# A change to a kernel

A Trainium2 kernel in Tile. Each change is traced through the code before it is run; then its result is given, and at the end why.

## The reference

~~~python
import numpy as np
import jax
import jax.numpy as jnp
def _softmax(x, axis=-1):
    return jax.nn.softmax(x, axis=axis)
def _gelu(x):
    return jax.nn.gelu(x, approximate=True)
def _silu(x):
    return jax.nn.silu(x)
def _sigmoid(x):
    return jax.nn.sigmoid(x)
def _layernorm(x, axis=-1, eps=1e-05):
    m = jnp.mean(x, axis=axis, keepdims=True)
    v = jnp.var(x, axis=axis, keepdims=True)
    return (x - m) / jnp.sqrt(v + eps)
def _scatter_add(tgt, idx, src, axis=0):
    return tgt.at[idx].add(src)
def _segment_sum(src, seg, n):
    return jax.ops.segment_sum(src, seg, n)
kernel_name = 'mk_prb_d1_jaxref_r4_eb16c9'
def setup_inputs(seed: int=0):
    np.random.seed(seed)
    _w = jnp.asarray
    def _L0_attn_setup():
        import jax, jax.numpy as jnp
        import numpy as np
        D_MODEL = 256
        STATE_DIM = 64
        BATCH = 4
        SEQ_LEN = 1024
        key = jax.random.key(seed)
        k_u, k_B, k_C = jax.random.split(key, 3)
        u = jax.random.normal(k_u, (BATCH, SEQ_LEN, D_MODEL), dtype=jnp.float32)
        log_lambda = jnp.linspace(2.94, 4.6, STATE_DIM, dtype=jnp.float32)
        B_w = jax.random.normal(k_B, (STATE_DIM, D_MODEL), dtype=jnp.float32) / np.sqrt(D_MODEL)
        C_w = jax.random.normal(k_C, (D_MODEL, STATE_DIM), dtype=jnp.float32) / np.sqrt(STATE_DIM)
        D = jnp.ones((D_MODEL,), dtype=jnp.float32)
        return {'u': u, 'log_lambda': log_lambda, 'B_w': B_w, 'C_w': C_w, 'D': D}
    _L0_attn_in = _L0_attn_setup()
    def _L0_ffn_setup():
        import jax, jax.numpy as jnp
        import numpy as np
        B, S, D, E, F = (4, 512, 256, 8, 1024)
        MIN_CAPACITY = 4
        def _make_waff():
            g = D // E
            scale = E / D
            w = np.zeros((E, D), np.float32)
            for i in range(E):
                w[i, i * g:(i + 1) * g] = scale
            return jnp.asarray(w)
        key = jax.random.key(seed)
        ks = jax.random.split(key, 6)
        inputs = jax.random.normal(ks[0], (B, S, D), dtype=jnp.float32)
        W1 = jax.random.normal(ks[1], (E, D, F), dtype=jnp.float32) * (1.0 / np.sqrt(D))
        b1 = jnp.zeros((E, F), dtype=jnp.float32)
        W2 = jax.random.normal(ks[2], (E, F, D), dtype=jnp.float32) * (1.0 / np.sqrt(F))
        b2 = jnp.zeros((E, D), dtype=jnp.float32)
        return {'inputs': inputs, 'waff': _make_waff(), 'W1': W1, 'b1': b1, 'W2': W2, 'b2': b2, 'affinity_threshold': jnp.float32(0.5)}
    _L0_ffn_in = _L0_ffn_setup()
    _d = {'L0_attn_u': _L0_attn_in['u'], 'L0_attn_log_lambda': _L0_attn_in['log_lambda'], 'L0_attn_B_w': _L0_attn_in['B_w'], 'L0_attn_C_w': _L0_attn_in['C_w'], 'L0_attn_D': _L0_attn_in['D'], 'L0_ffn_waff': _L0_ffn_in['waff'], 'L0_ffn_W1': _L0_ffn_in['W1'], 'L0_ffn_b1': _L0_ffn_in['b1'], 'L0_ffn_W2': _L0_ffn_in['W2'], 'L0_ffn_b2': _L0_ffn_in['b2'], 'L0_ffn_affinity_threshold': _L0_ffn_in['affinity_threshold']}
    _x0 = _d['L0_attn_u']
    _d['L0_attn_u'] = jax.random.normal(jax.random.fold_in(jax.random.key(seed), 1), (16, 512, 256), dtype=_x0.dtype)
    del _x0
    return _d
def reference(L0_attn_u, L0_attn_log_lambda, L0_attn_B_w, L0_attn_C_w, L0_attn_D, L0_ffn_waff, L0_ffn_W1, L0_ffn_b1, L0_ffn_W2, L0_ffn_b2, L0_ffn_affinity_threshold):
    def _L0_attn_ref(u, log_lambda, B_w, C_w, D):
        import jax, jax.numpy as jnp
        import numpy as np
        D_MODEL = 256
        STATE_DIM = 64
        BATCH = 4
        SEQ_LEN = 1024
        batch, seq_len, d = u.shape
        Bu = jnp.einsum('bld,nd->bln', u, B_w)
        lam = jax.nn.sigmoid(log_lambda)
        t = jnp.arange(seq_len, dtype=lam.dtype)
        kernel = lam[None, :] ** t[:, None]
        fft_len = 1
        while fft_len < 2 * seq_len:
            fft_len *= 2
        K_hat = jnp.fft.rfft(kernel, n=fft_len, axis=0)
        Bu_hat = jnp.fft.rfft(Bu, n=fft_len, axis=1)
        h_hat = K_hat[None, :, :] * Bu_hat
        h = jnp.fft.irfft(h_hat, n=fft_len, axis=1)[:, :seq_len, :]
        y = jnp.einsum('bln,dn->bld', h, C_w) + D * u
        return y
    def _L0_ffn_ref(inputs, waff, W1, b1, W2, b2, affinity_threshold):
        import jax, jax.numpy as jnp
        import numpy as np
        B, S, D, E, F = (4, 512, 256, 8, 1024)
        MIN_CAPACITY = 4
        def _make_waff():
            g = D // E
            scale = E / D
            w = np.zeros((E, D), np.float32)
            for i in range(E):
                w[i, i * g:(i + 1) * g] = scale
            return jnp.asarray(w)
        num = jnp.einsum('bsd,ed->bse', inputs, waff)
        x_norm = jnp.linalg.norm(inputs, axis=-1, keepdims=True)
        w_norm = jnp.linalg.norm(waff, axis=-1)
        aff = num / (x_norm * w_norm[None, None, :] + 1e-09)
        router_probs = jax.nn.softmax(aff, axis=-1)
        cap = jnp.floor(S * jax.nn.sigmoid(aff.mean() - affinity_threshold)).astype(jnp.int32)
        cap = jnp.minimum(jnp.maximum(cap, MIN_CAPACITY), S)
        tcr = jax.nn.one_hot(jnp.argmax(router_probs, axis=-1), E, dtype=inputs.dtype)
        order = jnp.argsort(-aff, axis=1)
        ranks = jnp.argsort(order, axis=1)
        ecr = (ranks < cap).astype(inputs.dtype)
        dispatch = tcr * ecr
        masks = jnp.moveaxis(dispatch, -1, 0)
        def body(acc, expert):
            W1e, b1e, W2e, b2e, me = expert
            xi = inputs * me[..., None]
            h = jax.nn.gelu(xi @ W1e + b1e, approximate=False)
            return (acc + (h @ W2e + b2e), None)
        out, _ = jax.lax.scan(body, jnp.zeros_like(inputs), (W1, b1, W2, b2, masks))
        return out
    x = L0_attn_u
    xn = _layernorm(x, axis=-1)
    x = x + _L0_attn_ref(xn, L0_attn_log_lambda, L0_attn_B_w, L0_attn_C_w, L0_attn_D) + _L0_ffn_ref(xn, L0_ffn_waff, L0_ffn_W1, L0_ffn_b1, L0_ffn_W2, L0_ffn_b2, L0_ffn_affinity_threshold)
    return x
_drawn_inputs = setup_inputs
def setup_inputs(seed=0):
    import zlib
    import numpy as np
    out = dict(_drawn_inputs(seed))
    spreads = {'L0_attn_D': (1.0, 0.2), 'L0_ffn_b1': (0.0, 0.302), 'L0_ffn_b2': (0.0, 0.1)}
    factors = {}
    for name, (base, spread) in spreads.items():
        noise = np.random.default_rng([zlib.crc32(name.encode()), seed]).standard_normal(out[name].shape)
        drawn = base * np.exp(spread * noise) if base else spread * noise
        out[name] = jnp.asarray(drawn.astype(out[name].dtype))
    for name, factor in factors.items():
        out[name] = (out[name] * factor).astype(out[name].dtype)
    return out
~~~

## The kernel

This version passes the check below. Parts that the changes do not touch are left out, as marked.

~~~python
from contextlib import ExitStack
import concourse.bass as bass
import concourse.tile as tile
from concourse import mybir
from concourse._compat import with_exitstack
from concourse.masks import make_identity
F32 = mybir.dt.float32
BF16 = mybir.dt.bfloat16
I32 = mybir.dt.int32
AF = mybir.ActivationFunctionType
ALU = mybir.AluOpType
AX = mybir.AxisListType
P = 128
B, S, D = 16, 512, 256
NS = 64
NE = 8
NF = 1024
NC = S // P
NT = B * NC
NTOK = B * S
ND = D // P
NFC = NF // P
HB = B // 2
HT = NT // 2
HTOK = NTOK // 2
PAIR = 2 * P
NP1 = 9
NP2 = (NTOK - NP1 * PAIR) // PAIR
NSING = NE
NG2 = NP2 + NSING
NHI1 = 2 * NP1
NHI2 = 2 * NP2 + NSING
WROW = ND * NF + NFC * D + NFC
NST = 4
ROW = NST + D
FAR = 16384.0
BIG = 8192.0
LN_EPS = 1e-5
AFF_EPS = 1e-9
MIN_CAPACITY = 4.0
CH = 8
# ... lines 42 to 57 left out
):
    nc = tc.nc
    PSUM = bass.MemoryType.PSUM
    dram = ctx.enter_context(tc.tile_pool(name="dram", bufs=1, space=bass.MemoryType.DRAM))
    row_d = dram.tile([NTOK, ROW], F32, name="row_d")
    z_d = dram.tile([NE, D], F32, name="z_d")
    x_rows = x.rearrange("b s d -> (b s) d")
    const = ctx.enter_context(tc.tile_pool(name="const", bufs=1))
    wpool = ctx.enter_context(tc.tile_pool(name="wpool", bufs=3))
    xsp = ctx.enter_context(tc.tile_pool(name="xs", bufs=3))
    hid = ctx.enter_context(tc.tile_pool(name="hid", bufs=2))
    held = ctx.enter_context(tc.tile_pool(name="held", bufs=NP1))
    ps_x = ctx.enter_context(tc.tile_pool(name="ps_x", bufs=1, space=PSUM))
    ps_h = ctx.enter_context(tc.tile_pool(name="ps_h", bufs=2, space=PSUM))
    ps_o = ctx.enter_context(tc.tile_pool(name="ps_o", bufs=1, space=PSUM))
    front_pools = ExitStack()
    fcon = front_pools.enter_context(tc.tile_pool(name="fcon", bufs=1))
    ident = const.tile([P, P], F32, name="ident")
    make_identity(nc, ident)
    ones = const.tile([P, P], F32, name="ones")
    nc.gpsimd.memset(ones, 1.0)
    wcat = fcon.tile([P, ND, NS + NE], F32, name="wcat")
    cw_sb = fcon.tile([P, D], F32, name="cw_sb")
    d_sb = const.tile([P, D], F32, name="d_sb")
    lam = const.tile([P, 1], F32, name="lam")
    thr_sb = const.tile([P, 1], F32, name="thr_sb")
    b1_sb = const.tile([P, NE, NFC], F32, name="b1_sb")
    b2_sb = const.tile([NE, D], F32, name="b2_sb")
# ... lines 86 to 94 left out
    def iota(pattern, name, mult=0, base=0, dt=F32):
        t = const.tile([P] + [n for _, n in pattern], dt, name=name)
        nc.gpsimd.iota(t, pattern, base=base, channel_multiplier=mult, allow_small_or_imprecise_dtypes=True)
        return t
# ... lines 99 to 101 left out
    ones_s = const.tile([P, S], F32, name="ones_s")
    nc.vector.memset(ones_s, 1.0)
    lam_all = fcon.tile([P, S], F32, name="lam_all")
    nc.vector.tensor_scalar(lam_all, ones_s, lam, None, ALU.mult)
    wide = fcon.tile([P, 2, ND, P], F32, name="wide")
    nc.vector.memset(wide, 0.0)
    wmean = fcon.tile([P, NS + NE], F32, name="wmean")
    wn = const.tile([P, NE], F32, name="wn")
    with tc.tile_pool(name="ps_w", bufs=1, space=PSUM) as ps_w:
        pw = ps_w.tile([P, 2, NS + NE], F32, name="pw")
        for dc in range(ND):
            nc.tensor.matmul(out=pw[:, 0, :], lhsT=ones, rhs=wcat[:, dc, :], start=(dc == 0), stop=(dc == ND - 1))
        nc.vector.tensor_scalar(wmean, pw[:, 0, :], -1.0 / D, None, ALU.mult)
        for dc in range(ND):
            nc.vector.tensor_add(wide[:, 0, dc, 0 : NS + NE], wcat[:, dc, :], wmean)
            nc.vector.tensor_add(wide[:, 1, dc, NS : 2 * NS], wcat[:, dc, :NS], wmean[:, :NS])
            nc.vector.tensor_add(wide[:, 1, dc, 0:NE], wcat[:, dc, NS:], wmean[:, NS:])
        wsq = fcon.tile([P, ND, NE], F32, name="wsq")
# ... lines 120 to 122 left out
        wss = const.tile([P, NE], F32, name="wss")
        nc.vector.tensor_copy(wss, pw[:, 1, :NE])
        wr = const.tile([P, NE], F32, name="wr")
        nc.scalar.activation(wn, wss, AF.Sqrt)
        nc.vector.tensor_scalar_max(wr, wn, 1e-30)
        nc.vector.reciprocal(wr, wr)
        nc.vector.tensor_mul(wr, wr, wss)
        nc.vector.tensor_add(wn, wn, wr)
        nc.vector.tensor_scalar_mul(wn, wn, 0.25 * D**0.5)
# ... lines 132 to 135 left out
    ones_b = const.tile([P, P], BF16, name="ones_b")
    nc.vector.tensor_copy(ones_b, ones)
    tri = const.tile([P, P], BF16, name="tri")
# ... lines 139 to 141 left out
    vals = const.tile([P, 2, HT, 2], BF16, name="vals")
# ... lines 143 to 145 left out
    v_f = const.tile([P, 1], F32, name="v_f")
# ... lines 147 to 150 left out
    for hf in range(2):
        nc.vector.tensor_copy(vals5[:, hf, :, :, 0], u_i.unsqueeze(2).to_broadcast([P, NC, HB]))
        nc.vector.tensor_scalar(vals5[:, hf, :, :, 1], v_t[:, hf, :, :], v_f, None, ALU.add)
    mvr = const.tile([P, B, NC, NST], F32, name="mvr")
    nc.gpsimd.memset(mvr, 0.0)
    numr = const.tile([P, S], F32, name="numr")
    aff = const.tile([P, 2, NC, HB, NE], F32, name="aff")
    disp = const.tile([P, 2, HT, NE], BF16, name="disp")
    rank = const.tile([P, 2, NE, HT], F32, name="rank")
    lo1 = const.tile([P, NT, P], BF16, name="lo1")
    pt1 = const.tile([P, HT, 2, NHI1], BF16, name="pt1")
    lo = const.tile([P, 2, HT], F32, name="lo")
    n1 = const.tile([P, NE], F32, name="n1")
    p1 = const.tile([P, NE], F32, name="p1")
    inv1 = const.tile([P, NHI1], I32, name="inv1")
    inv1n = const.tile([P, NHI1], I32, name="inv1n")
    inv_g = const.tile([P, NHI2], I32, name="inv_g")
    inv_s = const.tile([P, NHI2], I32, name="inv_s")
    gei1 = const.tile([P, NP1], I32, name="gei1")
    gei2 = const.tile([P, NG2], I32, name="gei2")
    mslot1 = const.tile([P, NHI1], F32, name="mslot1")
    mslot2 = const.tile([P, NHI2], F32, name="mslot2")
    call = const.tile([P, D], F32, name="call")
    NQ = B // 2
    xts, x4s, burs, hTs, halfs, prss = {}, {}, {}, {}, {}, {}
    def load(q, xt2=None, x4=None):
        xt2 = xt2 or fin.tile([P, 2, ND, S], F32, name="xt2", bufs=2)
        nc.sync.dma_start(out=xt2, in_=xt[q].rearrange("p (h dc s) -> p h dc s", h=2, dc=ND))
        xts[q] = xt2
        for h in range(2):
            t = x4[h] if x4 else fin.tile([P, NC, D], F32, name="x4", bufs=4)
            nc.sync.dma_start(out=t, in_=x[2 * q + h].rearrange("(p c) d -> p c d", p=P))
            x4s[q, h] = t
    def project(q):
        bur = burs[q] = held.tile([P, S], F32, name="bur", tag="y")
        for h in range(2):
            pb = ps_f.tile([P, S], F32, name="pb", tag="f")
            m = P if h else NS + NE
            for dc in range(ND):
                nc.tensor.matmul(
# ... lines 191 to 198 left out
            npart = fin.tile([P, S], F32, name="npart", bufs=2)
            nc.scalar.copy(npart[nrow : nrow + NE, :], pb[nrow : nrow + NE, :])
            k = 2 * q + h
            queue = nc.gpsimd if q < NQ // 2 else nc.scalar
            queue.dma_start(out=numr[k * NE : (k + 1) * NE, :], in_=npart[nrow : nrow + NE, :])
            nc.scalar.copy(bur[rows, :], pb[rows, :])
    def moments(q):
        for h in range(2):
            st = fin.tile([P, NC, 6], F32, name="st", bufs=2)
            for c in range(NC):
                nc.vector.bn_stats(out=st[:, c, :], in_=x4s[q, h][:, c, :])
            for c in range(NC):
                nc.vector.bn_aggr(out=mvr[:, 2 * q + h, c, 0:2], in_=st[:, c, :])
    def roots(q):
        r2 = fin.tile([P, 2, NC], F32, name="r2", bufs=2)
        r0 = fin.tile([P, 2, NC], F32, name="r0", bufs=2)
        nc.vector.tensor_scalar(
            r2, mvr[:, 2 * q : 2 * q + 2, :, 1], 0.25, 0.25 * LN_EPS, ALU.mult, ALU.add
        )
        nc.scalar.activation(r0, r2, AF.Sqrt)
        halfs[q] = r0, r2
    def inverses(q):
        r0, r2 = halfs[q]
        rs = mvr[:, 2 * q : 2 * q + 2, :, 2]
        r1 = fin.tile([P, 2, NC], F32, name="r1", bufs=2)
        nc.vector.reciprocal(r1, r0)
        nc.vector.tensor_mul(r1, r1, r2)
        nc.vector.tensor_add(r1, r1, r0)
        nc.vector.reciprocal(rs, r1)
    def scaled(q):
        prs = ps_f.tile([P, NC, P], F32, name="prs", tag="f")
        for c in range(NC):
            for h in range(2):
                nc.tensor.matmul(
                    out=prs[h * NS : (h + 1) * NS, c, :],
                    lhsT=mvr[:, 2 * q + h, c, 2:3].to_broadcast([P, NS]),
                    rhs=ident,
                    start=True,
                    stop=True,
                )
        prss[q] = prs
    def recur(q):
        bur = burs[q].rearrange("n (p c) -> n c p", c=NC)
        nc.vector.tensor_mul(bur, bur, prss[q])
        hT = hTs[q] = fin.tile([P, S], F32, name="hT", bufs=2)
        nc.vector.tensor_tensor_scan(
            out=hT, data0=lam_all, data1=burs[q], initial=0.0, op0=ALU.mult, op1=ALU.add
        )
    def outputs(q):
        hTc = hTs[q].rearrange("n (p c) -> n c p", c=NC)
        rows_out = []
        for h in range(2):
            yr = fin.tile([P, NC, ROW], F32, name="yrow", bufs=4)
            nc.scalar.copy(yr[:, :, 0:NST], mvr[:, 2 * q + h, :, :])
            rows_out.append(yr)
        for c2 in range(NC // 2):
            py = [ps_y.tile([P, 2, D], F32, name=f"py{h}") for h in range(2)]
            for k in range(2):
                c = 2 * c2 + k
                for h in range(2):
                    rows = slice(h * NS, (h + 1) * NS)
                    nc.tensor.matmul(
                        out=py[h][:, k, :], lhsT=hTc[rows, c, :], rhs=cw_sb[rows, :], start=True, stop=True
                    )
            for h in range(2):
                nc.scalar.copy(rows_out[h][:, 2 * c2 : 2 * c2 + 2, NST:], py[h])
        for h in range(2):
            b = 2 * q + h
            nc.scalar.dma_start(
                out=row_d[b * S : (b + 1) * S, :].rearrange("(p c) d -> p c d", p=P), in_=rows_out[h]
            )
    def urgent():
        return tc.high_priority()
    def small(pool, name, n=NE):
        return pool.tile([P, n], F32, name=name)
    def shifted(pool, name, v, add, bits):
        i = pool.tile([P, NE], I32, name=f"{name}_i")
        r = small(pool, name)
        nc.vector.tensor_scalar(i, v, float(add), None, ALU.add)
        nc.vector.tensor_single_scalar(i, i, bits, ALU.logical_shift_right)
        nc.vector.tensor_copy(r, i)
        return r
    def summed(pool, name, v):
        r = small(pool, name)
        nc.vector.tensor_tensor_scan(
            out=r, data0=ones_s[:, :NE], data1=v, initial=0.0, op0=ALU.mult, op1=ALU.add
        )
        return r
    def ranks(hf, rt, banks, tags, meanwhile=(None, None, None)):
        shape = [P, NC, HB]
        full = [P, HT, NE]
        def stat(k):
            return mvr[:, hf * HB : (hf + 1) * HB, :, k].rearrange("p b c -> p c b")
        q = rt.tile(shape, F32, name="q")
        nc.vector.tensor_mul(q, stat(1), stat(2))
        nc.vector.tensor_mul(q, q, stat(2))
        xr = rt.tile(shape, F32, name="xr")
        xi = rt.tile(shape, F32, name="xi")
# ... lines 297 to 303 left out
        den = rt.tile(full, F32, name="den", tag="den")
# ... lines 305 to 318 left out
        pn = banks[0].tile([P, NC, HB * NE], F32, name="pn", tag=tags[0])
# ... lines 320 to 328 left out
        best = rt.tile([P, HT], F32, name="best")
        bneg = rt.tile(full, F32, name="bneg", tag="bneg")
# ... lines 331 to 337 left out
        pr = banks[1].tile([P, 2, NE, HT], F32, name="pp", tag=tags[1])
# ... lines 339 to 343 left out
        run = rt.tile([P, NE, HT], F32, name="run")
# ... lines 345 to 352 left out
        ex = rt.tile([P, NE, HT], F32, name="ex")
# ... lines 354 to 359 left out
    def settle(hf, pr, ex, base):
        nc.vector.tensor_add(rank[:, hf], ex, pr[:, 0])
        nc.vector.tensor_tensor(
            rank[:, hf], rank[:, hf], base.unsqueeze(2).to_broadcast([P, NE, HT]), ALU.subtract
        )
    def experts_of(rt, tag, g_e, ge_i, ends):
        for g0, n, end in ends:
            ge = rt.tile([P, n, NE], F32, name=f"ge{tag}{g0}")
            nc.vector.tensor_tensor(
                ge,
                end.unsqueeze(1).to_broadcast([P, n, NE]),
                iota_g[:, :n].unsqueeze(2).to_broadcast([P, n, NE]),
                ALU.is_le,
            )
            nc.vector.tensor_reduce(g_e[:, g0 : g0 + n], ge, AX.X, ALU.add)
        nc.vector.tensor_scalar_min(ge_i, g_e, float(NE - 1))
    def halves(rt, tag, slot, n):
        s_i = rt.tile([P, n], I32, name=f"s_i{tag}")
        hi = rt.tile([P, n], F32, name=f"hi{tag}")
        nc.vector.tensor_copy(s_i, slot)
        nc.vector.tensor_single_scalar(s_i, s_i, 7, ALU.logical_shift_right)
        nc.vector.tensor_copy(hi, s_i)
        return hi
    def low_rows(hf, t0):
        nc.vector.tensor_tensor(
            lo1[:, hf * HT + t0 : hf * HT + t0 + CH, :],
            iota_lo.unsqueeze(1).to_broadcast([P, CH, P]),
            lo[:, hf, t0 : t0 + CH].unsqueeze(2).to_broadcast([P, CH, P]),
            ALU.is_equal,
        )
    def first_routing(rt, meanwhile):
# ... lines 391 to 395 left out
        before = small(rt, "before")
        nc.vector.tensor_sub(before, a_end, avail)
        nc.vector.tensor_scalar(room, before, -1.0, float(NP1), ALU.mult, ALU.add)
        nc.vector.scalar_tensor_tensor(out=p1, in0=room, scalar=0.0, in1=avail, op0=ALU.max, op1=ALU.min)
        g_e = small(rt, "g_e1", NP1)
        experts_of(rt, "a", g_e, gei1, ((0, NP1, a_end),))
        lim = small(rt, "lim1")
        nc.vector.tensor_scalar_mul(lim, p1, float(PAIR))
# ... lines 404 to 407 left out
        slot = rt.tile(shape, F32, name="slot1")
        far = rt.tile(shape, F32, name="far1")
# ... lines 410 to 413 left out
        pos = rt.tile([P, HT], F32, name="pos1")
# ... lines 415 to 419 left out
        eq = rt.tile([P, HT, NHI1], BF16, name="eq1")
# ... lines 421 to 430 left out
        pv = ps_o.tile([P, 2, NHI1], F32, name="pv1", tag="po")
# ... lines 432 to 447 left out
    def second_routing(rt, pt2, ps):
# ... lines 449 to 481 left out
        g_e = small(rt, "g_e2", NG2)
        experts_of(rt, "b", g_e, gei2, ((0, NP2, p_end), (NP2, NSING, s_end)))
        pos = rt.tile([P, 2, HT], F32, name="pos2")
        for hf in range(2):
            shape = [P, NE, HT]
            def over(v):
                return v.unsqueeze(2).to_broadcast(shape)
            slot = rt.tile(shape, F32, name="slot2", tag="den")
            far = rt.tile(shape, F32, name="far2", tag="bneg")
# ... lines 491 to 504 left out
        pv = ps.tile([P, 2, NHI2], F32, name="pv2", tag="m")
        for t0 in range(0, NT, CH):
            ts = slice(t0, t0 + CH)
            eq = rt.tile([P, CH, NHI2], BF16, name="eq2", tag="mp", bufs=2)
# ... lines 509 to 536 left out
    def bias_shares(zp):
        gb = zp.tile([P, NE * (NFC * NE + 1)], F32, name="gb")
        nc.vector.memset(gb, 0.0)
        nc.scalar.activation(
            gb.rearrange("p (e k) -> p e k", e=NE)[:, :, : NFC * NE].rearrange("p e (c m) -> p e c m", m=NE)[:, :, :, 0],
            b1_sb,
            AF.Gelu,
        )
        fold = zp.tile([P, NE], F32, name="fold")
        nc.vector.tensor_add(fold, ident[:, 0:NE], ident[:, 32 : 32 + NE])
        nc.vector.tensor_add(fold, fold, ident[:, 64 : 64 + NE])
        crow = zp.tile([P, D], F32, name="crow")
        nc.vector.memset(crow, 0.0)
        pz = ps_f.tile([P, 2, D], F32, name="pz", tag="f")
        w2 = {}
        def load_w2(i):
            e, c = divmod(4 * i, NFC)
            w2[i] = zp.tile([P, 4, D], F32, name="w2s", bufs=2)
            k = ND * NF + c * D
            nc.sync.dma_start(
                out=w2[i], in_=w[e * P : (e + 1) * P, k : k + 4 * D].rearrange("p (c d) -> p c d", c=4)
            )
        def products(i):
            for c in range(4):
                m = 4 * i + c
                j = m % 3
                e = m // NFC
                nc.tensor.matmul(
                    out=pz[32 * j : 32 * j + NE, 0, :],
                    lhsT=gb[:, m * NE + 0 : (m + 1) * NE],
                    rhs=w2[i][:, c, :],
                    start=(m < 3),
                    stop=(m >= NE * NFC - 3),
                )
        def shares():
            for j in range(3):
                nc.scalar.copy(crow[32 * j : 32 * j + NE, :], pz[32 * j : 32 * j + NE, 0, :])
            pca = ps_f.tile([P, 2, D], F32, name="pca", tag="f")
            nc.tensor.matmul(out=pca[:, 0, :], lhsT=ones, rhs=crow, start=True, stop=False)
            nc.tensor.matmul(out=pca[:, 0, :], lhsT=ones[:NE, :], rhs=b2_sb, start=False, stop=True)
            nc.tensor.matmul(out=pca[:NE, 1, :], lhsT=fold, rhs=crow, start=True, stop=True)
            nc.scalar.copy(call, pca[:, 0, :])
            z8 = zp.tile([NE, D], F32, name="z8")
            nc.scalar.copy(z8, pca[:NE, 1, :])
            nc.scalar.dma_start(out=z_d, in_=z8)
        return load_w2, products, shares
    def gather(t, src, idx):
        nc.gpsimd.indirect_dma_start(
            out=t, out_offset=None, in_=src, in_offset=bass.IndirectOffsetOnAxis(ap=idx, axis=0)
        )
    def expert(g, gei):
        return nc.sync.value_load(gei[0:1, g : g + 1], min_val=0, max_val=NE - 1)
    def weights(e):
        ws = wpool.tile([P, WROW], F32, name="ws", tag="ws")
        nc.sync.dma_start(out=ws, in_=w[bass.ds(e * P, P), :])
        return ws
    def bias_row(e):
        zb = fp.tile([P, D], F32, name="zb", bufs=3)
        nc.sync.dma_start(out=zb, in_=z_d[bass.ds(e, 1), :].to_broadcast([P, D]))
        return zb
    def turned(xn, n, px_pool):
        px = px_pool.tile([P, ND, PAIR], F32, name="px", tag="px")
        for dc in range(ND):
            for s in range(n):
                nc.tensor.transpose(px[:, dc, s * P : (s + 1) * P], xn[:, s, dc * P : (dc + 1) * P], ident)
        xsT = hid.tile([P, ND, PAIR], F32, name="xsT")
        nc.vector.tensor_copy(xsT[:, :, : n * P], px[:, :, : n * P])
        return xsT
    def hidden(ws, xsT, n, po_pool, between):
        nt = n * P
        w1s = ws[:, : ND * NF]
        w2s = ws[:, ND * NF : ND * NF + NFC * D]
        b1s = ws[:, ND * NF + NFC * D :]
        hs = hid.tile([P, NFC, PAIR], F32, name="hs", tag="hs")
        for c2 in range(NFC // 2):
            ph = ps_h.tile([P, 2, PAIR], F32, name="ph", tag="ph")
            for k in range(2):
                c = 2 * c2 + k
                for dc in range(ND):
                    nc.tensor.matmul(
                        out=ph[:, k, :nt],
                        lhsT=w1s[:, dc * NF + c * P : dc * NF + (c + 1) * P],
                        rhs=xsT[:, dc, :nt],
                        start=(dc == 0),
                        stop=(dc == ND - 1),
                    )
            for k in range(2):
                c = 2 * c2 + k
                nc.scalar.activation(hs[:, c, :nt], ph[:, k, :nt], AF.Gelu, bias=b1s[:, c : c + 1])
            between(c2)
        po = po_pool.tile([P, 2, D], F32, name="po", tag="po")
        for s in range(n):
            for c in range(NFC):
                nc.tensor.matmul(
                    out=po[:, s, :],
                    lhsT=hs[:, c, s * P : (s + 1) * P],
                    rhs=w2s[:, c * D : (c + 1) * D],
                    start=(c == 0),
                    stop=(c == NFC - 1),
                )
        return po
    def rows_of(src_x, src_row, inv, k0, n, stats_only=False):
        if stats_only:
            xs = xsp.tile([P, 2, D], F32, name="xs")
            yr = xsp.tile([P, 2, NST], F32, name="st")
        else:
            xs = fp.tile([P, 2, D], F32, name="sums", bufs=7)
            yr = fp.tile([P, 2, ROW], F32, name="yr", bufs=4)
        for s in range(n):
            gather(xs[:, s, :], src_x, inv[:, k0 + s : k0 + s + 1])
        for s in range(n):
            if stats_only:
                gather(
                    yr[:, s, :],
                    src_row.rearrange("t (k n) -> (t k) n", n=NST),
                    inv1n[:, k0 + s : k0 + s + 1],
                )
            else:
                gather(yr[:, s, :], src_row, inv[:, k0 + s : k0 + s + 1])
        return xs, yr
    def normal(xs, st, n):
        xn = xsp.tile([P, 2, D], F32, name="xn", bufs=2)
        for s in range(n):
            nc.vector.tensor_scalar(
                xn[:, s, :], xs[:, s, :], st[:, s, 0:1], st[:, s, 2:3], ALU.subtract, ALU.mult
            )
        return xn
    def rests(xs, yr, xn, n):
        v = fp.tile([P, 2, D], F32, name="v", tag="v")
        def over(t):
            return t.unsqueeze(1).to_broadcast([P, n, D])
        r = xs[:, :n, :]
        nc.vector.tensor_add(r, r, yr[:, :n, NST:])
        nc.vector.tensor_tensor(v[:, :n, :], xn[:, :n, :], over(d_sb), ALU.mult)
        nc.vector.tensor_add(r, r, v[:, :n, :])
        nc.vector.tensor_tensor(r, r, over(call), ALU.add)
    def finish(zb, y, r, inv, mslot, k0, n):
        v = fp.tile([P, 2, D], F32, name="w", tag="v")
        nc.vector.tensor_tensor(
            v[:, :n, :], y[:, :n, :], zb.unsqueeze(1).to_broadcast([P, n, D]), ALU.subtract
        )
        for s in range(n):
            nc.vector.scalar_tensor_tensor(
                out=r[:, s, :], in0=v[:, s, :], scalar=mslot[:, k0 + s : k0 + s + 1], in1=r[:, s, :],
                op0=ALU.mult, op1=ALU.add,
            )
            put = nc.gpsimd.indirect_dma_start(
                out=out,
                out_offset=bass.IndirectOffsetOnAxis(ap=inv[:, k0 + s : k0 + s + 1], axis=0),
                in_=r[:, s, :],
                in_offset=None,
                bounds_check=NTOK - 1,
                oob_is_err=False,
            )
            tc.declare_no_dep(put.ins, group="rows", reason="a token has one slot, and so one writer")
            tc.add_to_no_dep_group("rows", put.ins)
    def capacity(mk, ps):
        cap = small(mk, "cap", 1)
        col = small(mk, "col", 1)
        nc.vector.tensor_reduce(col, aff.rearrange("p h c b e -> p (h c b e)"), AX.X, ALU.add)
        pm = ps.tile([P, 1], F32, name="pm", tag="m")
        with urgent():
            nc.tensor.matmul(out=pm, lhsT=ones, rhs=col, start=True, stop=True)
        nc.vector.tensor_scalar(cap, pm, 1.0 / (NT * P * NE), thr_sb, ALU.mult, ALU.subtract)
        nc.scalar.activation(cap, cap, AF.Exp, scale=-1.0)
        nc.vector.tensor_scalar_add(cap, cap, 1.0)
        nc.vector.reciprocal(cap, cap)
        nc.vector.tensor_scalar_mul(cap, cap, float(S))
        cap_i = mk.tile([P, 1], I32, name="cap_i")
        nc.vector.tensor_copy(cap_i, cap)
        cap_r = small(mk, "cap_r", 1)
        nc.vector.tensor_copy(cap_r, cap_i)
        above = small(mk, "above", 1)
        nc.vector.tensor_tensor(above, cap_r, cap, ALU.is_gt)
        nc.vector.tensor_sub(cap, cap_r, above)
        nc.vector.tensor_scalar(cap, cap, MIN_CAPACITY, float(S), ALU.max, ALU.min)
        return cap
    def capacity_mask(mk, pt2, ps):
        cap = capacity(mk, ps)
        pa = ps.tile([P, S], F32, name="pa", tag="m")
        with urgent():
            for c in range(NC):
                nc.tensor.transpose(pa[:, c * P : (c + 1) * P], affc[:, c, :], ident)
        row = mk.tile([P, S], F32, name="row")
        nc.vector.tensor_copy(row.rearrange("k (p c) -> k c p", c=NC), pa.rearrange("k (c p) -> k c p", c=NC))
        junk = mk.tile([P, S], F32, name="junk")
        cnt = mk.tile([P, 1], F32, name="cnt")
        plus = mk.tile([P, 1], F32, name="plus")
        sgn = mk.tile([P, 1], F32, name="sgn")
        kth = mk.tile([P, 1], F32, name="kth")
        tmp1 = mk.tile([P, 1], F32, name="tmp1")
        nc.vector.tensor_scalar(junk, row, 0.0, None, ALU.is_ge, ALU.add, accum_out=cnt)
        nc.vector.tensor_tensor(plus, cnt, cap, ALU.is_ge)
        nc.vector.tensor_scalar(sgn, plus, 2.0, -1.0, ALU.mult, ALU.add)
        nc.vector.tensor_scalar(tmp1, cap, 2.0, -float(S + 1), ALU.mult, ALU.add)
        nc.vector.tensor_mul(tmp1, tmp1, plus)
        nc.vector.tensor_sub(kth, tmp1, cap)
        nc.vector.tensor_scalar_add(kth, kth, float(S + 1))
        srow = mk.tile([P, S], F32, name="srow", tag="srow")
        nc.vector.tensor_scalar(srow, row, sgn, None, ALU.mult)
        found = mk.tile([P, 1], I32, name="found")
        cand = mk.tile([P, 1], I32, name="cand")
        take = mk.tile([P, 1], I32, name="take")
        nc.vector.memset(found, 0)
        for bit in range(30, -1, -1):
            nc.vector.tensor_single_scalar(cand, found, 1 << bit, ALU.bitwise_or)
            nc.vector.tensor_scalar(
                junk, srow, cand.bitcast(F32), None, ALU.is_ge, ALU.add, accum_out=cnt
            )
            nc.vector.tensor_tensor(take, cnt, kth, ALU.is_ge)
            nc.vector.copy_predicated(found, take, cand)
        least = mk.tile([P, 1], F32, name="least")
        nc.vector.tensor_mul(least, found.bitcast(F32), sgn)
        sel = mk.tile([P, S], F32, name="sel")
        nc.vector.tensor_scalar(sel, row, least, None, ALU.is_gt, ALU.add, accum_out=cnt)
        nc.vector.tensor_sub(tmp1, cap, cnt)
        tie = mk.tile([P, S], F32, name="tie", tag="affc")
        nc.vector.tensor_scalar(tie, row, least, None, ALU.is_equal)
        nc.vector.tensor_tensor_scan(
            out=junk, data0=ones_s, data1=tie, initial=0.0, op0=ALU.mult, op1=ALU.add
        )
        nc.vector.scalar_tensor_tensor(
            out=junk, in0=junk, scalar=tmp1, in1=tie, op0=ALU.is_le, op1=ALU.mult
        )
        nc.vector.tensor_add(sel, sel, junk)
        ps_s = ps.tile([P, S], F32, name="ps_s", tag="m")
        selc = sel.rearrange("k (p c) -> k c p", c=NC)
        with urgent():
            for c in range(NC):
                nc.tensor.transpose(ps_s[:, c * P : (c + 1) * P], selc[:, c, :], ident)
        own = mk.tile([P, 2, NC, HB * NE], F32, name="own", tag="srow")
        nc.vector.tensor_tensor(
            own,
            disp.rearrange("p h (c b) e -> p h c (b e)", c=NC),
            ps_s.rearrange("p (c h k) -> p h c k", c=NC, h=2),
            ALU.mult,
        )
        mtok = mk.tile([P, NT], F32, name="mtok")
        nc.vector.tensor_reduce(mtok, own.rearrange("p h c (b e) -> p (h c b) e", e=NE), AX.X, ALU.add)
        for tag, pt, nt, nhi, mslot in (("1", pt1, HT, NHI1, mslot1), ("2", pt2, NT, NHI2, mslot2)):
            pk = ps.tile([P, nhi], F32, name=f"pk{tag}", tag="m")
            for t0 in range(0, nt, CH):
                ts = slice(t0, t0 + CH)
                mp = mk.tile([P, CH, nhi], BF16, name="mp", tag="mp", bufs=2)
                nc.vector.tensor_tensor(
                    mp, pt[:, ts, 1, :], mtok[:, ts].unsqueeze(2).to_broadcast([P, CH, nhi]), ALU.mult
                )
                with urgent():
                    for t in range(t0, t0 + CH):
                        nc.tensor.matmul(
                            out=pk, lhsT=lo1[:, t, :], rhs=mp[:, t - t0, :], start=(t == 0), stop=(t == nt - 1)
                        )
            nc.vector.tensor_single_scalar(mslot, pk, 0.0, ALU.is_gt)
    PE, DVE, ACT, POOL, SP = (e.engine for e in (nc.tensor, nc.vector, nc.scalar, nc.gpsimd, nc.sync))
    wss = {}
    rows = {}
    def fetch1(g):
        wss[g] = weights(expert(g, gei1))
    def gather1(g):
        if g < NP1:
            rows[g] = rows_of(x_rows, row_d[:HTOK, :], inv1, 2 * g, 2, stats_only=True)
    HQ = NQ // 2
    with front_pools:
        fin = front_pools.enter_context(tc.tile_pool(name="fin", bufs=2))
        rt1 = front_pools.enter_context(tc.tile_pool(name="rt1", bufs=1))
        ps_f = front_pools.enter_context(tc.tile_pool(name="ps_f", bufs=2, space=PSUM))
        ps_y = front_pools.enter_context(tc.tile_pool(name="ps_y", bufs=1, space=PSUM))
        with tc.manual_schedule(engines={PE, DVE, ACT, POOL, SP}):
            for q in range(HQ + 2):
                load(q)
            x_late = wpool.tile([P, WROW], F32, name="x_late", tag="ws")
            late = [
                dict(
                    xt2=hid.tile([P, 2, ND, S], F32, name="xt_late", tag="hs"),
                    x4=[
                        x_late[:, k * NC * D : (k + 1) * NC * D].rearrange("p (c d) -> p c d", c=NC)
                        for k in (2 * j, 2 * j + 1)
                    ],
                )
                for j in range(2)
            ]
            load(HQ + 2, **late[0])
            for q in range(HQ):
                project(q)
                moments(q)
                roots(q)
                if q > 0:
                    scaled(q - 1)
                    recur(q - 1)
                inverses(q)
                if q > 1:
                    outputs(q - 2)
            def meanwhile_roots():
                scaled(HQ - 1)
            def meanwhile_products():
                outputs(HQ - 2)
                project(HQ)
            def meanwhile_ranks():
                recur(HQ - 1)
                outputs(HQ - 1)
                project(HQ + 1)
            routed = first_routing(rt1, (meanwhile_roots, meanwhile_products, meanwhile_ranks)).ins
            fetch1(0)
            load(HQ + 3, **late[1])
            fetch1(1)
            gather1(0)
            gather1(1)
            gather1(2)
        with tc.issue_after(routed):
            for q in range(HQ, NQ):
                if q > HQ + 1:
                    project(q)
                moments(q)
                roots(q)
                inverses(q)
                scaled(q)
                recur(q)
                outputs(q)
    with (
        tc.tile_pool(name="fp", bufs=2) as fp,
        tc.tile_pool(name="pt", bufs=1) as ptp,
        tc.tile_pool(name="mk", bufs=1) as mk,
        tc.tile_pool(name="ps_f2", bufs=1, space=PSUM) as ps_f,
        tc.tile_pool(name="ps_x2", bufs=1, space=PSUM) as ps_x2,
        tc.tile_pool(name="ps_o2", bufs=1, space=PSUM) as ps_o2,
        tc.tile_pool(name="ps_m", bufs=1, space=PSUM) as ps_m,
    ):
        pt2 = ptp.tile([P, NT, 2, NHI2], BF16, name="pt2")
        second_routing(mk, pt2, ps_m)
        affc = mk.tile([P, NC, P], F32, name="affc", tag="affc")
        nc.vector.tensor_copy(
            affc.rearrange("p c (h k) -> p h c k", h=2), aff.rearrange("p h c b e -> p h c (b e)")
        )
        capacity_mask(mk, pt2, ps_m)
        load_w2, products, shares = bias_shares(mk)
        order = list(range(NP1))
        for g in range(NP2):
            order.append(NP1 + g)
            if g % 3 == 1:
                order.append(NP1 + NP2 + g // 3)
        steps = NP1 + NG2
        assert len(order) == steps
        xns, xsTs, zbs = {}, {}, {}
        def span(i):
            g = order[i] - NP1
            return (2 * i, 2) if g < 0 else (2 * g, 2) if g < NP2 else (NP2 + g, 1)
        def gathered(i):
            if i < NP1:
                gather1(i)
            elif i < steps:
                rows[i] = rows_of(x_rows, row_d, inv_g, *span(i))
        def summed_up(i):
            if i < steps:
                n = span(i)[1]
                with urgent():
                    xns[i] = normal(*rows[i], n)
                if i >= NP1:
                    rests(*rows[i], xns[i], n)
        def turn(i):
            if i < steps:
                with urgent():
                    xsTs[i] = turned(xns[i], span(i)[1], (ps_x, ps_x2)[i % 2])
        def fetched(i):
            if i < NP1:
                fetch1(i)
            elif i < steps:
                e = expert(order[i] - NP1, gei2)
                wss[i] = weights(e)
                zbs[i] = bias_row(e)
        AHEAD = 4
        FIRST = 3
        pieces = list(range(NE * NFC // 4))
        held_y = {}
        waiting = None
        done = 0
        with tc.manual_schedule(engines={PE, DVE, POOL, SP}):
            summed_up(0)
            turn(0)
            summed_up(1)
            for i in range(steps):
                fetched(i + 2)
                if i >= NP1:
                    zbs[i] = bias_row(expert(order[i] - NP1, gei2))
                if i > NP1:
                    finish(zbs[i - 1], po, rows[i - 1][0], inv_s, mslot2, *span(i - 1))
                if i + 3 < NP1:
                    gathered(i + 3)
                elif i + 3 == NP1:
                    for k in range(AHEAD):
                        gathered(NP1 + k)
                elif i >= NP1:
                    gathered(i + AHEAD)
                now = [pieces.pop(0) for _ in range(4) if pieces] if FIRST <= i < NP1 else []
                for k in now:
                    load_w2(k)
                def between(c2):
                    if c2 == NFC // 4:
                        turn(i + 1)
                    if c2 < len(now):
                        products(now[c2])
                po = hidden(wss[i], xsTs[i], span(i)[1], (ps_o, ps_o2)[i % 2], between)
                if now and not pieces:
                    shares()
                if i < NP1:
                    held_y[i] = held.tile([P, 2, D], F32, name="y", tag="y")
                    nc.scalar.copy(held_y[i], po)
                summed_up(i + 2)
                if waiting is not None:
                    zb, rows1 = waiting
                    rests(*rows1, normal(*rows1, 2), 2)
                    finish(zb, held_y[done], rows1[0], inv1, mslot1, 2 * done, 2)
                    done += 1
                    waiting = None
                elif i > NP1 and (i - NP1) % 3 == 1 and done < NP1:
                    waiting = (bias_row(expert(done, gei1)), rows_of(x_rows, row_d, inv1, 2 * done, 2))
            finish(zbs[steps - 1], po, rows[steps - 1][0], inv_s, mslot2, *span(steps - 1))
        assert done == NP1 and waiting is None and not pieces
def kernel(**inputs):
    import concourse.bacc as _bacc
    import numpy as _np
    from concourse.bass_utils import run_bass_kernel_spmd as _run
    def flat(name):
        return _np.asarray(inputs[name])
    w1 = flat("L0_ffn_W1").reshape(NE, ND, P, NF).transpose(0, 2, 1, 3).reshape(NE * P, ND * NF)
    w2 = flat("L0_ffn_W2").reshape(NE, NFC, P, D).transpose(0, 2, 1, 3).reshape(NE * P, NFC * D)
    b1 = flat("L0_ffn_b1").reshape(NE, NFC, P)
    u = flat("L0_attn_u")
    given = {
        "x": u,
        "xt": u.reshape(B // 2, 2, S, ND, P).transpose(0, 4, 1, 3, 2).reshape(B // 2, P, 2 * ND * S),
        "log_lambda": flat("L0_attn_log_lambda"),
        "bwT": flat("L0_attn_B_w").T,
        "cwT": flat("L0_attn_C_w").T,
        "dskip": flat("L0_attn_D"),
        "waffT": flat("L0_ffn_waff").T,
        "w": _np.concatenate([w1, w2, b1.transpose(0, 2, 1).reshape(NE * P, NFC)], axis=1),
        "b1": b1.transpose(2, 0, 1).reshape(P, NE * NFC),
        "b2": flat("L0_ffn_b2"),
        "thr": flat("L0_ffn_affinity_threshold").reshape(1),
    }
    nc = _bacc.Bacc("TRN2", target_bir_lowering=False, num_devices=1)
    arrays, args = {}, []
    for name, a in given.items():
        a = _np.ascontiguousarray(a)
        arrays[f"in_{name}_dram"] = a
        args.append(
            nc.dram_tensor(f"in_{name}_dram", a.shape, mybir.dt.from_np(a.dtype), kind="ExternalInput").ap()
        )
    out = nc.dram_tensor("out_0_dram", (NTOK, D), F32, kind="ExternalOutput").ap()
    with tile.TileContext(nc) as tc:
        ssm_moe_kernel(tc, *args, out)
    r = _run(nc, [arrays], core_ids=[0])
    return r.results[0]["out_0_dram"].reshape(B, S, D)
~~~

## The check

Each version is built for the chip and then run in the instruction-level simulator with its race detector on. The run must end, and the outputs must be finite and agree with the reference within bounds. A version can fail by a data race, a semaphore race, a deadlock, NaN or inf, wrong values, a read of memory that it has not written, or a refusal by the build. The simulator fills memory that was never written with NaN and refuses most reads of bytes that still belong to an earlier tile. Tile gives a tile its slot at its first write; tiles of one tag take their slots in the order in which the code first writes them, while other ready work may be reordered; a deadlock over slots is found when the kernel is built. The race detector takes semaphore waits and drains, with what follows from them, as order. Queue order serves between TensorE's matmuls and transposes, except in the row-tile case below; on another engine it does not order a compute instruction's write after an earlier compute instruction's read, whatever the distance. It also counts as data races, when nothing orders them, two engines on one PSUM bank and 32-partition quadrant, reads included; two matmuls from different row tiles of one tiling mode into one bank and quadrant; and two Pool instructions in which different Q7 cores both read or both write the same 16 partitions, the cores being counted from each operand's start partition. A wait on an engine's compute instruction covers its earlier compute instructions. Most reads of SBUF or PSUM bytes last written under another tensor's name are refused, padding included.

## Change 1, to the kernel above

~~~diff
--- before.py
+++ after.py
@@ -853,9 +853,9 @@
                 recur(q)
                 outputs(q)
     with (
-        tc.tile_pool(name="fp", bufs=2) as fp,
-        tc.tile_pool(name="pt", bufs=1) as ptp,
-        tc.tile_pool(name="mk", bufs=1) as mk,
+        tc.tile_pool(name="fp", bufs=2, reuse_waits="tile") as fp,
+        tc.tile_pool(name="pt", bufs=1, reuse_waits="tile") as ptp,
+        tc.tile_pool(name="mk", bufs=1, reuse_waits="tile") as mk,
         tc.tile_pool(name="ps_f2", bufs=1, space=PSUM) as ps_f,
         tc.tile_pool(name="ps_x2", bufs=1, space=PSUM) as ps_x2,
         tc.tile_pool(name="ps_o2", bufs=1, space=PSUM) as ps_o2,
@@ -900,16 +900,15 @@
             if i < NP1:
                 fetch1(i)
             elif i < steps:
-                e = expert(order[i] - NP1, gei2)
-                wss[i] = weights(e)
-                zbs[i] = bias_row(e)
+                wss[i] = weights(expert(order[i] - NP1, gei2))
         AHEAD = 4
-        FIRST = 3
-        pieces = list(range(NE * NFC // 4))
+        pieces = NE * NFC // 4
         held_y = {}
         waiting = None
         done = 0
         with tc.manual_schedule(engines={PE, DVE, POOL, SP}):
+            load_w2(0)
+            load_w2(1)
             summed_up(0)
             turn(0)
             summed_up(1)
@@ -926,16 +925,16 @@
                         gathered(NP1 + k)
                 elif i >= NP1:
                     gathered(i + AHEAD)
-                now = [pieces.pop(0) for _ in range(4) if pieces] if FIRST <= i < NP1 else []
-                for k in now:
-                    load_w2(k)
-                def between(c2):
-                    if c2 == NFC // 4:
+                def between(c2, i=i):
+                    k = 2 * i + c2 - 2
+                    if c2 == 1:
                         turn(i + 1)
-                    if c2 < len(now):
-                        products(now[c2])
+                    elif c2 > 1 and k < pieces:
+                        products(k)
+                        if k + 2 < pieces:
+                            load_w2(k + 2)
                 po = hidden(wss[i], xsTs[i], span(i)[1], (ps_o, ps_o2)[i % 2], between)
-                if now and not pieces:
+                if 2 * i + 2 == pieces:
                     shares()
                 if i < NP1:
                     held_y[i] = held.tile([P, 2, D], F32, name="y", tag="y")
@@ -950,7 +949,7 @@
                 elif i > NP1 and (i - NP1) % 3 == 1 and done < NP1:
                     waiting = (bias_row(expert(done, gei1)), rows_of(x_rows, row_d, inv1, 2 * done, 2))
             finish(zbs[steps - 1], po, rows[steps - 1][0], inv_s, mslot2, *span(steps - 1))
-        assert done == NP1 and waiting is None and not pieces
+        assert done == NP1 and waiting is None
 def kernel(**inputs):
     import concourse.bacc as _bacc
     import numpy as _np
~~~

### Trace

1. The hunks, in order:
   - Pools `fp`, `pt` and `mk` gain `reuse_waits="tile"`. Tags, bufs and shapes stay the same.
   - `fetched(i)` for i >= 9 now only loads weights, and its early `bias_row` is gone.
   - `FIRST` and the list `pieces` go, and `pieces` becomes 16.
   - `load_w2(0)` and `load_w2(1)` open the manual block (SP queue, tag `w2s`, bufs=2).
   - `between` captures i, runs `turn(i + 1)` at c2 == 1 instead of 2, runs `products(2i + c2 - 2)` at c2 = 2 and 3, and then issues `load_w2(k + 2)`.
   - `shares()` runs when 2i + 2 == 16.
   - The final assert drops `not pieces`.

2. Piece coverage. NFC = 8, so c2 runs 0..3.
   - i=0: c2=2 gives k=0 and c2=3 gives k=1.
   - i=3: k=6 and 7.
   - i=7: k=14 and 15.
   - i=8: k=16 and 17, both stopped by `k < pieces`.

   Each of the 16 pieces runs once, in rising order. m therefore runs 0..63, with `start=(m < 3)` on m=0,1,2 and `stop` on 61,62,63. Each of the three column positions (partitions 0, 32, 64) gets one start, and that start is its first matmul. The Trainium skill's PSUM page says `first_mm` clears bits over the bank and the written quadrants only. The three starts lie in different quadrants, so none clears another's sum.

3. Do the `w2s` slots hold? Loads 0 and 1 fill both slots. After `products(0)`, `load_w2(2)` takes slot 0, whose last reader is already in program order, so the tracked release gives SP a wait on PE. The last load is at k=13 (i=6, c2=3), which issues piece 15. k=14 and 15 issue none. Each `w2[k]` is assigned before `products(k)` reads it, so there is no missing key.

4. Can SP and PE wait on each other? SP order at i is: weights for i+2, (for i >= 9) a bias row, then `load_w2(2i+2)` and `load_w2(2i+3)`, and, at the end of a trip that sets `waiting`, a second bias row. `load_w2(2)` waits for PE's `products(0)` at i=0. That needs piece 0, `gb`, `wss[0]` and `xsTs[0]`, and `wss[0]` was fetched in the front. At i=1, PE uses `wss[1]`, also from the front. At i=2 it uses `wss[2]`, issued on SP at the top of i=0, before any load that waits for products. In general `wss[i+2]` precedes the loads that wait on trip i, so every edge points backwards in program order.

5. Can the two opening loads close a cycle through front memory? They may wait for front tiles that held those bytes. The front's remaining work (q = 4..7) needs `load(q)`, and all of those were issued on SP earlier, the last being `load(HQ + 3)`. Front output DMAs ride the ACT queue, and `numr` rides POOL or ACT. Nothing in the front waits for an SP instruction issued after these two, so the wait ends and only costs time.

6. `gb` is now wanted at i=0 rather than i=3. The writers, `memset(gb, 0.0)` and the Gelu over `b1_sb`, are traced by `bias_shares(mk)` before the manual block. Columns: the Gelu lands at 65e + 8c, while the lhsT slice starts at 64e + 8c. The value therefore sits in column e of the slice and the other columns are zeros. The last slice ends at 512, within 520. Part of `bias_shares` is flagged as possibly omitted, but the printed body covers these accesses.

7. Moving `turn(i + 1)` to c2=1. It reads `xns[i + 1]`, set by `summed_up(1)` before trip 0, or by `summed_up(i + 2)` in trip i-1.
   - `xsT` has 2 bufs. `xsTs[i+1]` takes the slot of i-1, last read by `hidden` in the previous trip.
   - `px` alternates `ps_x`/`ps_x2`, and the copy that emptied the older one came two trips earlier.
   - At i=17+ the guard `i < steps` still ends it.

   No wait on a later PE instruction arises.

8. Is `call` ready before `rests`? `shares()` now comes at the end of trip i=7, where before it was i=6. The first `rests` outside the held groups is in `summed_up(9)`, called in trip 7 by `summed_up(i + 2)`. The line order is `hidden`, `shares()`, the `held_y` copy, then `summed_up(i + 2)`. The write of `call` is therefore traced first and DVE waits for ACT. This has no spare trip, but it is right. `shares()` needs PE and ACT only, and neither waits there for `rests(9)`.

9. Is `z_d` written before it is read? Its DMA is in `shares()` at i=7. With the early `bias_row` removed, the first reader is `zbs[i] = bias_row(...)` at i=9. Had the old row remained in `fetched(9)` at i=7, it would have preceded the write. Its removal closes that.

10. `zbs` keys and slots. `zbs[9]` is set at i=9, and `finish(zbs[9], ...)` runs at i=10. The last, `zbs[steps-1]`, is set in the last trip. With 3 bufs around a waiting group: zb(10), W, zb(11), then zb(12) takes zb(10)'s slot, freed by `finish` in trip 11. zb(13) takes W's slot, finished at the end of trip 11. At most three rows are live, so there is no slot deadlock.

11. PSUM tag `f` in `ps_f2`, bufs=1. `pz` stays live through trips 0..7. `pca` is first written after the three copies out of `pz`, and the wait runs PE after ACT. No other printed tile in the second phase takes tag `f`. Hidden and output matmuls sit in other pools and so in other banks.

12. `reuse_waits="tile"`. The name suggests that a tile in a reused region waits for the earlier tiles it overlaps, instead of for the whole region. Either way the bytes need a wait on their previous users, and the printed tiles are written before they are read. A refusal or a missed wait is not excluded by this trace. Sizes are unchanged, so space is too.

13. Weighing. No printed line yields a race, a cycle, a missing key or a wrong sum. The riskiest new access is the read of `call` in `rests` for step 9, closed by `shares()` standing before `summed_up(i + 2)` in trip 7. The remaining doubt is the pool option with early DMA writes into front memory. The forecast is a pass.

Verdict before the run: it passes the check (chance of passing: 84 in 100).

### Result

The version passed the check. It also gave the right result on a Trainium2 chip.

## Why change 1 passed

A near version produced NaN or inf:

~~~text
NonfiniteError: z_d_58 has 32768 nan elements, 100%
~~~

From that version to this one:

~~~diff
--- before.py
+++ after.py
@@ -856,5 +856,5 @@
         tc.tile_pool(name="fp", bufs=2, reuse_waits="tile") as fp,
         tc.tile_pool(name="pt", bufs=1, reuse_waits="tile") as ptp,
-        tc.tile_pool(name="mk", bufs=1) as mk,
+        tc.tile_pool(name="mk", bufs=1, reuse_waits="tile") as mk,
         tc.tile_pool(name="ps_f2", bufs=1, space=PSUM) as ps_f,
         tc.tile_pool(name="ps_x2", bufs=1, space=PSUM) as ps_x2,
@@ -901,7 +901,5 @@
                 fetch1(i)
             elif i < steps:
-                e = expert(order[i] - NP1, gei2)
-                wss[i] = weights(e)
-                zbs[i] = bias_row(e)
+                wss[i] = weights(expert(order[i] - NP1, gei2))
         AHEAD = 4
         pieces = NE * NFC // 4
~~~

The easiest place to break was `z_d`, whose only writer is `nc.scalar.dma_start(out=z_d, in_=z8)` in `shares()`. The change spreads the products over two per trip, so `if 2 * i + 2 == pieces` now fires at the end of trip 7. In the kernel before, it fired at the end of trip 6.

The near version kept `zbs[i] = bias_row(e)` in `fetched(i)`. `fetched(9)` runs at the top of trip 7, before `shares()`. A read traced before the write gets no dependence on it, so it takes unwritten DRAM, which the simulator holds as NaN.

The message fits: 32768 = 128 × 256 elements, one `[P, D]` broadcast from `z_d`, whereas `z_d` itself has only 8 × 256 = 2048. The hunk at `fetched` removes that read, leaving the one under `if i >= NP1` in trip 9. The near version also had `mk` without the option, but `z_d` lives in the `dram` pool.

The deciding rule, that a read takes what was traced before it, comes from the code's order. The NaN fill comes from the check.

`call` holds by the same order: `shares()` precedes `summed_up(9)` in trip 7.

The trace in hindsight. The forecast was right. Step 9 decided it: it named the early `bias_row` in `fetched(9)` as preceding the write and its removal as the closing line, which is what the near run shows. Step 8 closed the matching risk for `call`.

Step 7 is false at "At i=17+ the guard `i < steps` still ends it": NP2 = 23 and NG2 = 31, so steps = 40, and the guard first stops `turn(i + 1)` at i = 39. Its conclusion stands.

Step 12 rested on a guess about `reuse_waits="tile"`; the pass in the simulator and the right result on the chip settle that doubt for this kernel, as they do step 5's early loads into front memory. Step 6 is wrong that part of `bias_shares` is flagged as possibly omitted: no marker of left-out lines stands inside it. Its count of the `gb` columns stands.

To carry over. When a change delays the step that writes a DRAM scratch tensor, find the first trip in which any prefetch helper reads it, and check that the write still stands earlier in program order.
